# A change to a kernel

A Trainium2 kernel in raw Bass. Each change is traced through the code before it is run; then its result is given, and at the end why.

## The kernel

This version passes the check below. Parts that the changes do not touch are left out, as marked.

~~~python
from contextlib import ExitStack
import numpy as np
import concourse.bass as bass
from concourse import mybir
F32 = mybir.dt.float32
F32R = mybir.dt.float32r
I32 = mybir.dt.int32
U32 = mybir.dt.uint32
ALU = mybir.AluOpType
ACT = mybir.ActivationFunctionType
AX_X = mybir.AxisListType.X
B, TOK, D = 8, 112, 512
NT = B * TOK
HALF = NT // 2
KD = D // 128
P = 128
TILES = NT // P
HALF_TILES = TILES // 2
MOST_TILES = TILES - HALF_TILES
T = 375
# ... lines 21 to 32 left out
E = 16
CAP = 256
BLK = 128
# ... lines 36 to 43 left out
    of = []
# ... lines 45 to 53 left out
        def sb(name, shape, dt=F32):
            return ctx.enter_context(nc.sbuf_tensor(name, shape, dt))
        self.x = sb("x", [P, TILES, D])
        self.xn_buffer = sb("xn", [128, TILES, D])
        self.xn = self.xn_buffer[:, :, :]
        self.xnT = sb("xnT", [128, KD, NT])
        self.ident = sb("ident", [128, 128])
        self.ones = sb("ones", [128, 128])
        self.before = sb("before", [P, P])
        self.tanh_g = sb("tanh_g", [128, 8])
        self.raw_g = sb("raw_g", [128, 8])
        self.eps = sb("eps", [128, 1])
# ... lines 66 to 87 left out
        self.banks = ctx.enter_context(nc.psum_tensor("bank", [128, 8, 512], F32))
        self.bank = [self.banks[:, i, :] for i in range(8)]
        self.key_ids = sb("key_ids", [P, T])
        self.ids_i = sb("ids_i", [P, TILES], I32)
        self.stats = sb("stats", [P, TILES, 6])
        self.mv = sb("mv", [P, TILES, 2])
        self.sd = sb("sd", [P, TILES])
        self.rstd = sb("rstd", [P, TILES])
# ... lines 96 to 98 left out
        self.state_rows, self.gamma, self.beta = (
            ctx.enter_context(self.nc.sbuf_tensor(n, [rows, D], F32))
            for n, rows in (("state_rows", B), ("gamma", P), ("beta", P)))
        self.select = ctx.enter_context(self.nc.sbuf_tensor("select", [B, B, TOK], F32))
    def sems(self, stage, *names):
        own = [self.nc.alloc_semaphore(f"{stage}_{n}") for n in names]
        self.used += own
        return own
# ... lines 107 to 112 left out
        loaded, made, masked = s.sems("setup", "loaded", "made", "masked")
        iota_i = ctx.enter_context(nc.sbuf_tensor("iota_i", [P, T], I32))
        block = ctx.enter_context(nc.Block())
# ... lines 116 to 126 left out
        def _(act):
            act.wait_ge(loaded, 16 * 3)
            act.activation(s.tanh_g[:, :], s.raw_g[:, :], ACT.Tanh)
# ... lines 130 to 165 left out
    shape = [BLK, MAX_BLOCKS // CLEARS * D // BLK, BLK]
# ... lines 167 to 174 left out
        stats_done, mv_done, sd_done, rstd_done, norm_done, tr_done = s.sems(
            name, "stats_done", "mv_done", "sd_done", "rstd_done", "norm_done", "tr_done")
        copied = s.sems(name, "copied")[0]
        block = ctx.enter_context(nc.Block())
# ... lines 179 to 218 left out
class Measure:
    def __init__(self, s, stage):
        self.s = s
        self.stats_done, self.mv_done, self.sd_done = s.sems(stage, "measured", "aggregated", "early_sd_done")
    def stats(self, dve, b):
        s = self.s
        dve.bn_stats(s.stats[:, b, :], s.x[:, b, :]).then_inc(self.stats_done, 1)
    def aggregate(self, dve, b, count):
        s = self.s
        if count:
            dve.wait_ge(self.stats_done, count)
        dve.bn_aggr(s.mv[:, b, :], s.stats[:, b, :]).then_inc(self.mv_done, 1)
    def roots(self, act, before=0):
        s = self.s
        act.wait_ge(self.mv_done, before + TILES - 1)
        act.activation(s.sd[:, 0:TILES - 1], s.mv[:, 0:TILES - 1, 1], ACT.Sqrt, bias=s.eps[0:P, :]).then_inc(self.sd_done, 1)
    def inverses(self, dve):
        s = self.s
        dve.wait_ge(self.sd_done, 1)
        dve.reciprocal(s.rstd[:, 0:TILES - 1], s.sd[:, 0:TILES - 1])
def measured_layernorm_stage(nc, s, name, beside=None, gate_loaded=None, beside_pool=None):
    with ExitStack() as ctx:
        sd_done, rstd_done, norm_done, tr_done, copied, parts_done, parts_copied = s.sems(
            name, "sd_done", "rstd_done", "norm_done", "tr_done", "copied", "parts_done", "parts_copied")
        if gate_loaded:
            parts = ctx.enter_context(nc.sbuf_tensor(f"{name}_parts", [128, NT], F32))
        block = ctx.enter_context(nc.Block())
        @block.sync
        def _(sp):
            if beside:
                beside(sp)
        if beside_pool:
            @block.gpsimd
            def _(pool):
                beside_pool(pool)
# ... lines 254 to 267 left out
        def _(act):
            last = slice(TILES - 1, TILES)
            act.activation(s.sd[:, last], s.mv[:, last, 1], ACT.Sqrt, bias=s.eps[0:P, :]).then_inc(sd_done, 1)
            for b in range(TILES):
                act.wait_ge(tr_done, b + 1)
                act.activation(s.xnT[:, :, b * P:(b + 1) * P],
                               s.bank[b % 4][:, 0:KD * P].rearrange("p (k t) -> p k t", k=KD), ACT.Copy)\
                   .then_inc(copied, 1)
# ... lines 276 to 305 left out
def router_stage(nc, s, name, top_k, layer, softmax, eps, shared, ring, capacity=None):
    NB = most_blocks(top_k)
    width, func, biases = shared.width, shared.func, shared.biases
    chunks = chunks_of(width)
    FC = len(chunks)
    PIECES = 2 * FC
    with ExitStack() as ctx:
        def sb(n, shape, dt=F32):
            return ctx.enter_context(nc.sbuf_tensor(f"{name}_{n}", shape, dt))
# ... lines 315 to 320 left out
        wg, wu, wd = shared.w[0]
        acted = sb("acted", [128, 2, HALF])
        hT = sb("hT", [128, FC, NT])
# ... lines 324 to 336 left out
        shifted = sb("shifted", [P, TILES, E])
# ... lines 338 to 358 left out
        upto = sb("upto", [P, E])
# ... lines 360 to 371 left out
        block = ctx.enter_context(nc.Block())
# ... lines 373 to 641 left out
class Ring:
    def __init__(self, nc, ctx, s, name, dram, width, biases):
        def sb(n, shape, dt=F32):
            return ctx.enter_context(nc.sbuf_tensor(f"{name}_{n}", shape, dt))
        self.dram, self.width, self.biases = dram, width, biases
        self.wg = sb("wg", [128, 2, KD, width])
        self.wu = sb("wu", [128, 2, KD, width])
        self.wd = sb("wd", [128, 2, len(chunks_of(width)), D])
# ... lines 650 to 672 left out
class Shared:
    def __init__(self, nc, ctx, s, name, w_gate, w_up, w_down, width, func, biases=None):
        self.name, self.dram, self.width, self.func, self.biases = name, (w_gate, w_up, w_down), width, func, biases
        FC = len(chunks_of(width))
        self.w = [[ctx.enter_context(nc.sbuf_tensor(f"{name}_shared_{n}{i}", shape, F32))
                   for n, shape in (("g", [128, KD, width]), ("u", [128, KD, width]), ("d", [128, FC, D]))] for i in range(2)]
        self.loaded = s.sems(name, "shared0", "shared1")
        self.stored = s.sems(name, "stored0", "stored1")
# ... lines 681 to 698 left out
def pairs_less_one(eng, s, top_k):
    at = 3 * MAX_BLOCKS + E
    return eng.value_load(s.table[0:1, at:at + 1], min_val=1, max_val=most_blocks(top_k) // 2 - 1)
class StateRows:
    def __init__(self, nc, ctx, s, d):
        def sb(n, shape):
            return ctx.enter_context(nc.sbuf_tensor(f"l2a_{n}", shape, F32))
        self.s, self.d = s, d
        self.w_in_loaded, self.loaded, self.state_done, self.state_copied, self.rows_done, self.rows_copied = s.sems(
            "l2a", "w_in_loaded", "loaded", "state_done", "state_copied", "rows_done", "rows_copied")
        self.w_in = sb("w_in", [128, KD, D])
        self.w_out = sb("w_out", [128, KD, D])
        self.b_in = sb("b_in", [128, KD])
        self.b_out = sb("b_out", [B, D])
        self.b_in_sum = sb("b_in_sum", [128, KD])
        self.state = sb("state", [128, KD, B])
    def load(self, sp):
        s, d = self.s, self.d
        sp.dma_start(self.w_in[:, :, :], d["l2_w_inT"].rearrange("(k p) n -> p k n", p=128)).then_inc(self.w_in_loaded, 16)
        loads = ((self.b_in[:, :], d["l2_b_in"]),
                 (self.w_out[:, :, :], d["l2_w_outT"].rearrange("(k p) n -> p k n", p=128)),
                 (self.b_out[:, :], d["l2_b_out"].partition_broadcast(B)),
                 (s.gamma[:, :], d["l2_gamma"].partition_broadcast(P)),
                 (s.beta[:, :], d["l2_beta"].partition_broadcast(P)))
        for dst, src in loads:
            sp.dma_start(dst, src).then_inc(self.loaded, 16)
    def prepare(self, pool):
        s = self.s
        pool.tensor_copy(s.select[:, :, :], s.ident[0:B, 0:B].unsqueeze(2).to_broadcast([B, B, TOK]))
        pool.wait_ge(self.loaded, 5 * 16)
        for vector in (s.beta, s.gamma):
            pool.tensor_scalar(vector[:, :], vector[:, :], s.tanh_g[0:P, 2:3], None, ALU.mult)
    def state_product(self, pe):
        s = self.s
# ... lines 733 to 739 stand in the diff
        s = self.s
# ... lines 741 to 747 stand in the diff
        dve.wait_ge(self.loaded, 5 * 16)
        dve.tensor_scalar(self.b_in_sum[:, :], self.b_in[:, :], s.coef_sum[:, :], None, ALU.mult)\
           .then_inc(self.state_copied, 1)
# ... lines 751 to 768 stand in the diff
        g_done, u_done, act_done, h_done, y_done, y_added, extra, combined, outputs_stored = s.sems(
            name, "g_done", "u_done", "act_done", "h_done", "y_done", "y_added", "extra", "combined", "outputs_stored")
        of = Measure(s, name)
        spare = sb("spare", [128, 1])
        gathered = s.sems(name, *[f"gathered{j}" for j in range(DEPTH)])
        wg, wu, wd = shared.w[1]
        acted = sb("acted", [128, 2, HALF])
        hT = sb("hT", [128, FC, NT])
        if biases:
# ... lines 778 to 783 stand in the diff
            if biases:
                sp.dma_start(bg[:, :], biases[0][:, E + 1, :]).then_inc(extra, 16)
                sp.dma_start(bu[:, :], biases[1][:, E + 1, :]).then_inc(extra, 16)
            if state:
                sp.wait_ge(outputs_stored, 1)
                state.load(sp)
# ... lines 790 to 797 stand in the diff
                                        bass.IndirectOffsetOnAxis(ap=s.slots[:, k, b:b + 1], axis=0))\
# ... lines 799 to 808 stand in the diff
                for weight, out, done in ((wg, s.bank[2 * (q % 2)], g_done), (wu, s.bank[2 * (q % 2) + 1], u_done)):
                    for k in range(KD):
# ... lines 811 to 830 stand in the diff
            for v in range(2):
                act.wait_ge(shared.stored[v], pairs * 16 + 17)
            act.copy(spare[:, :], s.ones[:, 0:1]).then_inc(outputs_stored, 1)
            if biases:
                act.wait_ge(extra, 32)
            for q in range(PIECES):
                f0, fn = chunks[q % FC]
                act.wait_ge(g_done, q + 1)
                if q >= 2:
# ... lines 840 to 868 stand in the diff
                up = s.bank[2 * (q % 2) + 1][0:fn, 0:HALF]
                if biases:
                    dve.scalar_tensor_tensor(out=out, in0=up, scalar=bu[0:fn, c:c + 1], in1=acted[0:fn, q % 2, :],
# ... lines 872 to 901 stand in the diff
    with ExitStack() as ctx:
        def sb(n, shape, dt=F32):
            return ctx.enter_context(nc.sbuf_tensor(f"{name}_{n}", shape, dt))
        (ids_copied, tx_done, xT_copied, g_done, u_done, act_done,
         h_done, th_done, hT_copied, y_done, y_copied) = s.sems(
            name, "ids_copied", "tx_done", "xT_copied", "g_done",
            "u_done", "act_done", "h_done", "th_done", "hT_copied", "y_done", "y_copied")
        g_biased, u_biased = s.sems(name, "g_biased", "u_biased")
        w_loaded, d_loaded, xg_loaded, stored = ring.w_loaded, ring.d_loaded, ring.xg_loaded, shared.stored
        wg, wu, wd, bias_rows = ring.wg, ring.wu, ring.wd, ring.bias_rows
# ... lines 912 to 918 left out
        hT = sb("hT", [128, 2, FC, BLK])
        y = sb("y", [BLK, 2, D])
        bank_g, bank_u, bank_x, bank_h, bank_y = s.bank[0:2], s.bank[2:4], s.bank[4], s.bank[5], s.bank[6:8]
        block = ctx.enter_context(nc.Block())
# ... lines 923 to 956 left out
        def _(pe):
# ... lines 958 to 967 left out
            def look_up(n):
                return (pe.value_load(s.table[0:1, bass.ds(n, 1)], min_val=0, max_val=1),
                        [pe.value_load(s.table[0:1, bass.ds(n + (w + 1) * MAX_BLOCKS, 1)], min_val=1,
                                       max_val=1 + load_inc(layer) * E // 2) for w in range(2)])
# ... lines 972 to 983 left out
            def turn_h(n, v, m):
                pe.wait_ge(h_done, n + 3)
# ... lines 986 to 989 left out
            def down(n, v, m, entry):
# ... lines 991 to 995 left out
                for c, (f0, fn) in enumerate(chunks):
                    mm = pe.matmul(bank_y[v][:, :], hT[0:fn, v, c, :],
                                   wd[0:fn, bass.ds(at, 1), c, :].rearrange("p o f -> p (o f)"),
                                   start=(c == 0), stop=(c == FC - 1))
                mm.then_inc(y_done, 1)
            def first():
# ... lines 1002 to 1018 stand in the diff
        @block.scalar
        def _(act):
            act.sem_inc(xT_copied, 1)
            act.sem_inc(stored[0], 1)
# ... lines 1023 to 1028 left out
            def hidden(n, v, m):
                act.wait_ge(g_done if bias_rows is None else g_biased, n + 1)
                act.wait_ge(h_done, n + 1)
                gate = bank_g[v][:, 0:width] if bias_rows is None else biased_g[:, v, :]
                act.activation(acted[:, v, :], gate, func).then_inc(act_done, 1)
# ... lines 1034 to 1044 left out
            def last(n, v, m):
# ... lines 1046 to 1050 left out
        def _(dve):
# ... lines 1052 to 1061 left out
            def product(n, v, m):
# ... lines 1063 to 1076 left out
            def copy_hT(n, v, m):
                dve.wait_ge(th_done, n + 3)
                dve.wait_ge(y_done, n + 1)
                whole, rest = width // 128, width % 128
# ... lines 1081 to 1091 left out
            def last(n, v, m):
# ... lines 1093 to 1097 left out
def routed_ffn(nc, s, d, layer, top_k, width, func, softmax, eps, capacity=None, then_recurrence=False):
    dram = tuple(d[f"l{layer}_{n}"] for n in ("wg", "wu", "wd"))
    biases = tuple(d[f"l{layer}_{n}"] for n in ("bg", "bu", "bd")) if layer == 0 else None
    bias_rows = d["l0_bias_rows"] if layer == 0 else None
    with ExitStack() as own:
        shared = Shared(nc, own, s, f"f{layer}", *dram, width, func, biases)
        with ExitStack() as of_ring:
            gate_loaded = s.sems(f"r{layer}", "gate_loaded")[0]
# ... lines 1106 to 1110 left out
            measured_layernorm_stage(nc, s, f"ln{2 * layer + 1}", beside=loads, gate_loaded=gate_loaded)
            router_stage(nc, s, f"r{layer}", top_k, layer, softmax, eps, shared, ring, capacity)
            routed_blocks_stage(nc, s, f"f{layer}b", layer, top_k, ring, shared, width, func)
        if then_recurrence:
            s.recurrence_vectors(own)
# ... lines 1116 to 1122 stand in the diff
            return ctx.enter_context(nc.sbuf_tensor(f"l2s_{n}", shape, F32))
        self.s = s
        self.loaded, self.exp_done, self.step, self.summed = s.sems("l2s", "loaded", "exp_done", "step", "summed")
        self.decay = sb("decay", [128, 1])
        self.decay_exp = sb("decay_exp", [128, 1])
# ... lines 1128 to 1131 left out
        self.weighted = sb("weighted", [128, 2, T])
    def load(self, sp, d):
        sp.dma_start(self.decay[:, :], d["l2_decay"].partition_broadcast(128)).then_inc(self.loaded, 16)
    def exponential(self, act):
        act.wait_ge(self.loaded, 16)
        act.activation(self.decay_exp[:, :], self.decay[:, :], ACT.Exp, scale=-1.0).then_inc(self.exp_done, 1)
# ... lines 1138 to 1159 left out
class ProjectWeights:
    def __init__(self, nc, ctx, s):
        def sb(n, shape, dt=F32):
            return ctx.enter_context(nc.sbuf_tensor(f"l0w_{n}", shape, dt))
        self.loaded = s.sems("l0w", "loaded")[0]
# ... lines 1165 to 1175 left out
def latent_project_stage(nc, s, d, a, w):
    with ExitStack() as ctx:
        def sb(n, shape, dt=F32):
            return ctx.enter_context(nc.sbuf_tensor(f"l0p_{n}", shape, dt))
# ... lines 1180 to 1184 left out
        w_kvc, w_kr, w_dq, ids_i, loaded = w.kvc, w.kr, w.dq, w.ids, w.loaded
# ... lines 1186 to 1189 left out
        block = ctx.enter_context(nc.Block())
        @block.sync
        def _(sp):
            sums.load(sp, d)
            a.load_weights(sp, d, 0)
            clear_scratch(sp, s)
# ... lines 1196 to 1282 left out
        def sb(n, shape, dt=F32):
            return ctx.enter_context(nc.sbuf_tensor(f"l0a_{n}", shape, dt))
# ... lines 1285 to 1288 left out
        of = Measure(s, "l0a")
        w_uq, w_uk, w_uv, w_o, w_qr0, w_qr1, loaded = a.w_uq, a.w_uk, a.w_uv, a.w_o, a.w_qr0, a.w_qr1, a.w_loaded
# ... lines 1291 to 1305 left out
        block = ctx.enter_context(nc.Block())
# ... lines 1307 to 1317 left out
        def _(sp):
            with sp.Fori(1, NG) as g:
                sp.wait_ge(w_done, g * W_DONE - W_DONE + 2 + GH)
                a.load_weights(sp, d, g)
# ... lines 1322 to 1506 left out
            def add(g, i):
                dve.wait_ge(y_done, g * TILES + i + 1)
                dve.wait_ge(y_added, 1 + g * TILES + i)
                dve.scalar_tensor_tensor(out=s.x[:, i, :], in0=s.bank[7][:, :],
                                         scalar=s.tanh_g[:, 0:1], in1=s.x[:, i, :],
                                         op0=ALU.mult, op1=ALU.add).then_inc(y_added, 1)
            def measure(g, b):
                dve.wait_ge(y_added, 1 + g * TILES + b + 1)
                dve.memset(spare[:, :], 0.0)
                of.stats(dve, b)
            def aggregate(g, b):
                dve.wait_ge(of.stats_done, g * TILES + b + 1)
                dve.memset(spare[:, :], 0.0)
                of.aggregate(dve, b, 0)
# ... lines 1521 to 1542 left out
        def sb(n, shape):
            return ctx.enter_context(nc.sbuf_tensor(f"l1w_{n}", shape, F32))
# ... lines 1545 to 1563 left out
def heads_attention_stage(nc, s, d, w):
    N = NG * B
    VB = 128
    with ExitStack() as ctx:
        def sb(n, shape, dt=F32):
            return ctx.enter_context(nc.sbuf_tensor(f"l1a_{n}", shape, dt))
# ... lines 1570 to 1574 left out
        of = Measure(s, "l1a")
# ... lines 1576 to 1589 left out
        block = ctx.enter_context(nc.Block())
# ... lines 1591 to 1618 left out
        def _(pool):
            pool.wait_ge(const, 64)
            pool.tensor_scalar(b_o[:, :], b_o[:, :], s.tanh_g[:, 1:2], None, ALU.mult).then_inc(o_added, 1)
            pool.wait_ge(o_added, 1)
            for b in range(TILES):
                pool.tensor_tensor(s.x[:, b, :], s.x[:, b, :], b_o[:, :], ALU.add).then_inc(o_added, 1)
# ... lines 1625 to 1724 left out
        def _(act):
# ... lines 1726 to 1743 left out
            def divide(i, j):
                act.wait_ge(inv_done, i + 1)
                act.activation(p[:, i % 2, j, :], p[:, i % 2, j, :], ACT.Copy,
                               scale=inv[:, i % 2, j:j + 1]).then_inc(p_done, 1)
# ... lines 1748 to 1773 left out
        def _(dve):
# ... lines 1775 to 1800 left out
            def add(i):
# ... lines 1802 to 1805 left out
                dve.wait_ge(y_done, m + 1)
                if m >= TILES:
                    dve.wait_ge(y_added, m - TILES + 1)
                else:
                    dve.wait_ge(o_added, t + 2)
                dve.scalar_tensor_tensor(out=s.x[:, t, :], in0=s.bank[7][:, :],
                                         scalar=s.tanh_g[:, 1:2], in1=s.x[:, t, :],
                                         op0=ALU.mult, op1=ALU.add).then_inc(y_added, 1)
                if i >= (NG - 1) * B:
                    dve.wait_ge(y_added, m + 1)
                    of.stats(dve, t)
                    of.aggregate(dve, t, t + 1)
            for i in range(N + 1):
# ... lines 1819 to 1823 left out
                if i < N:
                    invert(i)
                    add_value_bias(i)
                if i:
# ... lines 1828 to 1920 stand in the diff
        self.matrices = [ctx.enter_context(nc.sbuf_tensor(f"l3w_{n}", [128, KD, D], F32)) for n in "qkvo"]
    def load(self, sp, d):
        for dst, n, loaded in zip(self.matrices, "qkvo", self.loaded):
            sp.dma_start(dst[:, :, :], d[f"l3_w_{n}T"].rearrange("(k p) n -> p k n", p=128)).then_inc(loaded, 16)
def cache_attention_stage(nc, s, d, w, t):
    with ExitStack() as ctx:
        def sb(n, shape, dt=F32):
            return ctx.enter_context(nc.sbuf_tensor(f"l3a_{n}", shape, dt))
        (v_loaded0, v_loaded1, qk_done, qk_copied, vn_done, vn_copied, s_done, max_done, shift, e_done,
         inv_done, p_done, pt_done, pt_copied, zt_done, zt_copied, y_done, y_added) = s.sems(
# ... lines 1931 to 1933 left out
        of = Measure(s, "l3a")
# ... lines 1935 to 1952 left out
        block = ctx.enter_context(nc.Block())
# ... lines 1954 to 2118 left out
class Below:
    def __init__(self, nc, ctx, s, t):
        self.t = t
        self.done, self.tern_done = s.sems("f3", "below_done", "tern_done")
        self.rows = ctx.enter_context(nc.sbuf_tensor("f3_below", [128, 2, D], F32))
# ... lines 2124 to 2132 left out
def ternary_ffn_stage(nc, s, d, t, less):
    UNIT = 3
# ... lines 2135 to 2137 left out
    PIECES = 2 * L3_CHUNKS
    with ExitStack() as ctx:
        def sb(n, shape, dt=F32):
            return ctx.enter_context(nc.sbuf_tensor(f"f3_{n}", shape, dt))
        xhi_done, xlo_done, g_done, u_done, act_done, h_done, hi_done, lo_done, y_done, y_added = s.sems(
            "f3", "xhi_done", "xlo_done", "g_done", "u_done", "act_done", "h_done", "hi_done",
            "lo_done", "y_done", "y_added")
# ... lines 2145 to 2149 left out
        hT = sb("hT", [128, 2, 2, UNIT, NT], F32R)
        block = ctx.enter_context(nc.Block())
# ... lines 2152 to 2154 left out
        def _(sp):
            for c in range(RAWS, L3_CHUNKS):
                sp.wait_ge(tern_done, 3 * (c - RAWS + 1))
                t.load(sp, d, c)
        @block.gpsimd
        def _(pool):
            for i in range(2, 3 * L3_CHUNKS):
                less.make(pool, i)
# ... lines 2163 to 2247 left out
            def add(u):
                for b in range(TILES):
                    dve.wait_ge(y_done, u * TILES + b + 1)
                    if u:
                        dve.wait_ge(y_added, (u - 1) * TILES + b + 1)
                    dve.scalar_tensor_tensor(out=s.x[:, b, :], in0=s.bank[4 + (u * TILES + b) % 4][0:P, :],
                                             scalar=t.output_scale[0:P, :], in1=s.x[:, b, :],
                                             op0=ALU.mult, op1=ALU.add).then_inc(y_added, 1)
# ... lines 2256 to 2272 left out
        block = ctx.enter_context(nc.Block())
        @block.sync
        def _(sp):
            sp.dma_start(out.rearrange("b t d -> (b t) d").rearrange("(n p) d -> p n d", p=P), s.x[:, :, :]).then_inc(stored, 16)
            sp.wait_ge(stored, 16)
class Latent:
    def __init__(self, nc, ctx, s):
        def sb(name, shape):
            return ctx.enter_context(nc.sbuf_tensor(f"l0_{name}", shape, F32))
# ... lines 2282 to 2307 left out
    def __init__(self, nc, ctx):
        def sb(name, shape):
            return ctx.enter_context(nc.sbuf_tensor(f"l3_{name}", shape, F32))
        self.magnitudes = sb("magnitudes", [128, 3, L3_CHUNKS])
        self.total = sb("total", [128, 3])
        self.scale = sb("scale", [128, 3])
        self.half = sb("half", [128, 6])
        self.output_scale = sb("output_scale", [128, 1])
    def raws(self, nc, ctx, s):
        self.raw = ctx.enter_context(nc.sbuf_tensor("l3_raw", [128, RAWS, 3, D], F32))
        self.loaded = s.sems("l3", *[f"raw_loaded{j}" for j in range(RAWS)])
# ... lines 2319 to 2429 left out
def kernel(**inputs):
# ... lines 2431 to 2434 left out
    dram = {k[3:]: nc.dram_tensor(k, v.shape, mybir.dt.from_np(v.dtype), kind="ExternalInput").ap()
# ... lines 2436 to 2439 left out
~~~

## The check

Each version is built for the chip and then run in the instruction-level simulator with its race detector on. The run must end, and the outputs must be finite and agree with the reference within bounds. A version can fail by a data race, a semaphore race, a deadlock, NaN or inf, wrong values, a read of memory that it has not written, or a refusal by the build. The simulator fills memory that was never written with NaN and refuses most reads of bytes that still belong to an earlier tile.

## Change 1, to the kernel above

~~~diff
--- before.py
+++ after.py
@@ -733,7 +733,7 @@
         pe.wait_ge(self.w_in_loaded, 16)
         for m in range(KD):
             for k in range(KD):
-                mm = pe.matmul(s.bank[4][:, m * B:(m + 1) * B], self.w_in[:, k, m * 128:(m + 1) * 128],
+                mm = pe.matmul(s.bank[7][:, m * B:(m + 1) * B], self.w_in[:, k, m * 128:(m + 1) * 128],
                                s.ctx_sums[:, k, :], start=(k == 0), stop=(k == KD - 1))
         mm.then_inc(self.state_done, 1)
     def rows_product(self, pe):
@@ -741,7 +741,7 @@
         pe.wait_ge(self.loaded, 5 * 16)
         pe.wait_ge(self.state_copied, KD + 1)
         for k in range(KD):
-            mm = pe.matmul(s.bank[5][0:B, :], self.state[:, k, :], self.w_out[:, k, :], start=(k == 0), stop=(k == KD - 1))
+            mm = pe.matmul(s.bank[7][0:B, :], self.state[:, k, :], self.w_out[:, k, :], start=(k == 0), stop=(k == KD - 1))
         mm.then_inc(self.rows_done, 1)
     def copy_state(self, dve):
         s = self.s
@@ -751,18 +751,21 @@
         dve.wait_ge(self.state_copied, 1)
         dve.wait_ge(self.state_done, 1)
         for m in range(KD):
-            dve.tensor_scalar(self.state[:, m, :], s.bank[4][:, m * B:(m + 1) * B], self.b_in_sum[:, m:m + 1], 1.0 / T,
+            dve.tensor_scalar(self.state[:, m, :], s.bank[7][:, m * B:(m + 1) * B], self.b_in_sum[:, m:m + 1], 1.0 / T,
                               ALU.add, ALU.mult).then_inc(self.state_copied, 1)
     def copy_rows(self, dve):
         s = self.s
         dve.wait_ge(self.rows_done, 1)
-        dve.tensor_tensor(s.state_rows[:, :], s.bank[5][0:B, :], self.b_out[:, :], ALU.add).then_inc(self.rows_copied, 1)
+        dve.tensor_tensor(s.state_rows[:, :], s.bank[7][0:B, :], self.b_out[:, :], ALU.add).then_inc(self.rows_copied, 1)
 def combine_stage(nc, s, name, shared, layer, top_k, d=None):
     width, func, biases = shared.width, shared.func, shared.biases
     chunks = chunks_of(width)
     FC = len(chunks)
     PIECES = 2 * FC
     DEPTH = 8
+    BANKS = 3 if d else 4
+    gathers = [(k, b) for tiles in (range(HALF_TILES), range(HALF_TILES, TILES)) for k in range(top_k) for b in tiles]
+    last_of = {b: j for j, (k, b) in enumerate(gathers)}
     with ExitStack() as ctx:
         def sb(n, shape, dt=F32):
             return ctx.enter_context(nc.sbuf_tensor(f"{name}_{n}", shape, dt))
@@ -778,6 +781,7 @@
             bg, bu = sb("bg", [128, FC]), sb("bu", [128, FC])
         rows = sb("rows", [P, DEPTH, D])
         state = StateRows(nc, ctx, s, d) if d else None
+        recurrence = Recurrence(nc, ctx, s, of) if d else None
         block = ctx.enter_context(nc.Block())
         @block.sync
         def _(sp):
@@ -790,8 +794,7 @@
         @block.gpsimd
         def _(pool):
             pool.wait_ge(outputs_stored, 1)
-            for j in range(top_k * TILES):
-                k, b = j // TILES, j % TILES
+            for j, (k, b) in enumerate(gathers):
                 if j >= DEPTH:
                     pool.wait_ge(combined, j - DEPTH + 1)
                 pool.indirect_dma_start(rows[:, j % DEPTH, :], None, s.slot_rows,
@@ -799,10 +802,11 @@
                     .then_inc(gathered[j % DEPTH], 16)
             if state:
                 state.prepare(pool)
+                recurrence.shift_and_weigh(pool)
         @block.tensor
         def _(pe):
             pe.wait_ge(shared.loaded[1], 16 * 4)
-            for q in range(PIECES):
+            def piece(q):
                 half, (f0, fn) = q // FC, chunks[q % FC]
                 if q >= 2:
                     pe.wait_ge(h_done, q - 1)
@@ -811,20 +815,36 @@
                         mm = pe.matmul(out[0:fn, 0:HALF], weight[:, k, f0:f0 + fn],
                                        s.xnT[:, k, half * HALF:(half + 1) * HALF], start=(k == 0), stop=(k == KD - 1))
                     mm.then_inc(done, 1)
+            def product(b):
+                pe.wait_ge(h_done, FC if b < HALF_TILES else PIECES)
+                if b >= BANKS:
+                    pe.wait_ge(y_added, b - BANKS + 1)
+                for c, (f0, fn) in enumerate(chunks):
+                    mm = pe.matmul(s.bank[4 + b % BANKS][0:P, :], hT[0:fn, c, b * P:(b + 1) * P], wd[0:fn, c, :],
+                                   start=(c == 0), stop=(c == FC - 1))
+                mm.then_inc(y_done, 1)
+            for q in range(FC + 1):
+                piece(q)
                 if state and q == 2:
                     state.state_product(pe)
+            for b in range(HALF_TILES):
+                product(b)
+            for q in range(FC + 1, PIECES):
+                piece(q)
                 if state and q == 4:
                     state.rows_product(pe)
             if state:
                 pe.wait_ge(state.rows_copied, 1)
-            for b in range(TILES):
-                pe.wait_ge(h_done, FC if b < HALF_TILES else 2 * FC)
-                if b >= 4:
-                    pe.wait_ge(y_added, b - 3)
-                for c, (f0, fn) in enumerate(chunks):
-                    mm = pe.matmul(s.bank[4 + b % 4][0:P, :], hT[0:fn, c, b * P:(b + 1) * P], wd[0:fn, c, :],
-                                   start=(c == 0), stop=(c == FC - 1))
-                mm.then_inc(y_done, 1)
+                pe.wait_ge(h_done, PIECES - 1)
+                recurrence.spread_row(pe, 0)
+                recurrence.spread_row(pe, 1)
+            for b in range(HALF_TILES, TILES):
+                product(b)
+                if state and b < HALF_TILES + 2:
+                    recurrence.spread_row(pe, b - 1)
+            if state:
+                for b in range(HALF_TILES + 1, TILES):
+                    recurrence.spread_row(pe, b)
         @block.scalar
         def _(act):
             pairs = pairs_less_one(act, s, top_k)
@@ -840,29 +860,42 @@
                     act.wait_ge(h_done, q - 1)
                 kind = dict(bias=bg[0:fn, q % FC:q % FC + 1]) if biases else {}
                 act.activation(acted[0:fn, q % 2, :], s.bank[2 * (q % 2)][0:fn, 0:HALF], func, **kind).then_inc(act_done, 1)
-            of.roots(act)
+            if recurrence:
+                recurrence.scale(act)
+            else:
+                of.roots(act)
         @block.vector
         def _(dve):
-            added = [0]
-            def combine_some(upto, own=0):
-                if own:
-                    dve.wait_ge(y_added, own)
-                for j in range(added[0], min(upto, top_k * TILES)):
-                    k, b = j // TILES, j % TILES
+            added, own, measured = [0], [0], [0]
+            def share(pieces, products):
+                columns = 2 * KD * HALF * pieces + FC * D * products
+                return min(len(gathers), len(gathers) * columns //
+                           (2 * KD * HALF * PIECES + FC * D * (HALF_TILES if state else TILES)))
+            def combine_some(upto):
+                for j in range(added[0], upto):
+                    k, b = gathers[j]
                     dve.wait_ge(gathered[j % DEPTH], 16 * (j // DEPTH + 1))
-                    if j >= TILES:
-                        dve.wait_ge(combined, j - TILES + 1)
+                    group = HALF_TILES if b < HALF_TILES else MOST_TILES
+                    if k:
+                        dve.wait_ge(combined, j - group + 1)
+                    if b < own[0]:
+                        dve.wait_ge(y_added, b + 1)
                     dve.scalar_tensor_tensor(out=s.x[:, b, :], in0=rows[:, j % DEPTH, :],
                                              scalar=s.weights[:, b, k:k + 1], in1=s.x[:, b, :],
                                              op0=ALU.mult, op1=ALU.add).then_inc(combined, 1)
                     added[0] += 1
-            if biases:
-                dve.wait_ge(extra, 32)
-            combine_some(2)
-            for q in range(PIECES):
+                    measure()
+            def measure():
+                b = measured[0]
+                while b < own[0] and last_of[b] < added[0]:
+                    dve.wait_ge(combined, last_of[b] + 1)
+                    dve.wait_ge(y_added, b + 1)
+                    of.stats(dve, b)
+                    of.aggregate(dve, b, b + 1)
+                    b += 1
+                measured[0] = b
+            def hidden(q):
                 half, c, (f0, fn) = q // FC, q % FC, chunks[q % FC]
-                if state and q == 5:
-                    state.copy_rows(dve)
                 dve.wait_ge(u_done, q + 1)
                 dve.wait_ge(act_done, q + 1)
                 out = hT[0:fn, c, half * HALF:(half + 1) * HALF]
@@ -872,30 +905,135 @@
                                              op0=ALU.add, op1=ALU.mult).then_inc(h_done, 1)
                 else:
                     dve.tensor_tensor(out, up, acted[0:fn, q % 2, :], ALU.mult).then_inc(h_done, 1)
+            def add(b):
+                dve.wait_ge(y_done, b + 1)
+                dve.wait_ge(combined, added[0])
+                dve.scalar_tensor_tensor(out=s.x[:, b, :], in0=s.bank[4 + b % BANKS][0:P, :],
+                                         scalar=s.tanh_g[0:P, 4 + layer:5 + layer], in1=s.x[:, b, :],
+                                         op0=ALU.mult, op1=ALU.add).then_inc(y_added, 1)
+                own[0] += 1
+                measure()
+            if biases:
+                dve.wait_ge(extra, 32)
+            for q in range(FC + 1):
+                hidden(q)
                 if state and q == 3:
                     state.copy_state(dve)
-                combine_some(2 + 4 * (q + 1))
-            measured = [0]
-            def measure(own):
-                ready = min(own, added[0] - (top_k - 1) * TILES)
-                tiles = range(measured[0], ready)
-                for b in tiles:
-                    dve.wait_ge(combined, (top_k - 1) * TILES + b + 1)
-                    dve.wait_ge(y_added, b + 1)
-                    of.stats(dve, b)
-                for b in tiles:
-                    of.aggregate(dve, b, b + 1)
-                measured[0] = max(measured[0], ready)
-            rest = top_k * TILES - added[0]
-            for b in range(TILES):
-                dve.wait_ge(y_done, b + 1)
-                dve.wait_ge(combined, added[0])
-                dve.scalar_tensor_tensor(out=s.x[:, b, :], in0=s.bank[4 + b % 4][0:P, :],
-                                         scalar=s.tanh_g[0:P, 4 + layer:5 + layer], in1=s.x[:, b, :],
-                                         op0=ALU.mult, op1=ALU.add).then_inc(y_added, 1)
-                combine_some(top_k * TILES - rest + (b + 1) * rest // TILES, own=b + 1)
-                measure(b + 1)
+                combine_some(share(q + 1, 0))
+            for b in range(HALF_TILES):
+                add(b)
+                combine_some(share(FC + 1, b + 1))
+            for q in range(FC + 1, PIECES):
+                hidden(q)
+                if state and q == 4:
+                    state.copy_rows(dve)
+                combine_some(share(q + 1, HALF_TILES))
+            if recurrence:
+                recurrence.add_and_measure(dve, add)
+                return
+            for b in range(HALF_TILES, TILES):
+                add(b)
+                combine_some(share(PIECES, b + 1))
             of.inverses(dve)
+class Recurrence:
+    GROUPS = (slice(0, 3), slice(3, 5), slice(5, 7))
+    def __init__(self, nc, ctx, s, of_x):
+        def sb(n, shape):
+            return ctx.enter_context(nc.sbuf_tensor(f"l2r_{n}", shape, F32))
+        self.s, self.of_x, self.of = s, of_x, Measure(s, "l2r")
+        (self.beta_added, self.spread, self.own_sd_done, self.own_rstd_done, self.x_scaled, self.x_normed, self.row_added,
+         self.stats_done, self.mv_done, self.sd_done, self.rstd_done, self.shifted, self.normed, self.weighted,
+         self.finished) = s.sems(
+            "l2r", "beta_added", "spread", "own_sd_done", "own_rstd_done", "x_scaled", "x_normed", "row_added",
+            "stats_done", "mv_done", "sd_done", "rstd_done", "shifted", "normed", "weighted", "finished")
+        self.shift = sb("shift", [P, TILES])
+        self.own_shift = sb("own_shift", [P, TILES])
+        self.own_sd = sb("own_sd", [P, TILES])
+        self.rstd = sb("rstd", [P, TILES])
+        self.mv = sb("mv", [P, TILES, 2])
+    def spread_row(self, pe, b):
+        s = self.s
+        if b >= 4:
+            pe.wait_ge(self.row_added, b - 3)
+        select = s.select[:, :, :].rearrange("r b t -> r (b t)")
+        pe.matmul(s.bank[b % 4][0:P, :], select[:, b * P:(b + 1) * P], s.state_rows[:, :], start=True, stop=True)\
+          .then_inc(self.spread, 1)
+    def shift_and_weigh(self, pool):
+        s = self.s
+        for n in range(TILES + 3):
+            if n < TILES:
+                pool.wait_ge(self.x_normed, n + 1)
+                pool.tensor_tensor(s.x[:, n, :], s.x[:, n, :], s.beta[:, :], ALU.add).then_inc(self.beta_added, 1)
+            if n >= 3:
+                b = n - 3
+                pool.wait_ge(self.normed, b + 1)
+                pool.tensor_tensor(s.xn[:, b, :], s.xn[:, b, :], s.gamma[:, :], ALU.mult).then_inc(self.weighted, 1)
+    def own_root(self, act, group):
+        s, of = self.s, self.GROUPS[group]
+        act.wait_ge(self.of_x.mv_done, of.stop)
+        act.activation(self.own_sd[:, of], s.mv[:, of, 1], ACT.Sqrt, bias=s.eps[0:P, :]).then_inc(self.own_sd_done, 1)
+    def own_inverse(self, dve, group):
+        s, of = self.s, self.GROUPS[group]
+        dve.wait_ge(self.own_sd_done, group + 1)
+        dve.reciprocal(s.rstd[:, of], self.own_sd[:, of]).then_inc(self.own_rstd_done, 1)
+        dve.wait_ge(self.own_rstd_done, group + 1)
+        dve.scalar_tensor_tensor(out=self.own_shift[:, of], in0=s.mv[:, of, 0], scalar=-1.0, in1=s.rstd[:, of],
+                                 op0=ALU.mult, op1=ALU.mult).then_inc(self.x_scaled, 1)
+    def scale(self, act):
+        s = self.s
+        self.own_root(act, 0)
+        for n in range(TILES + 3):
+            if n < TILES:
+                act.wait_ge(self.x_scaled, 1 if n < 3 else 2 if n < 5 else 3)
+                act.activation(s.xn[:, n, :], s.x[:, n, :], ACT.Identity, bias=self.own_shift[:, n:n + 1],
+                               scale=s.rstd[:, n:n + 1]).then_inc(self.x_normed, 1)
+            if n in (2, 4):
+                self.own_root(act, n // 2)
+            if 2 <= n < TILES + 2:
+                b = n - 2
+                act.wait_ge(self.mv_done, b + 1)
+                act.activation(s.sd[:, b:b + 1], self.mv[:, b, 1:2], ACT.Sqrt, bias=s.eps[0:P, :]).then_inc(self.sd_done, 1)
+            if n >= 3:
+                b = n - 3
+                act.wait_ge(self.shifted, b + 1)
+                act.activation(s.xn[:, b, :], s.xn[:, b, :], ACT.Identity, bias=self.shift[:, b:b + 1],
+                               scale=self.rstd[:, b:b + 1]).then_inc(self.normed, 1)
+        self.of.roots(act)
+    def add_and_measure(self, dve, add_product):
+        s, of = self.s, self.of
+        self.own_inverse(dve, 0)
+        for n in range(TILES + 5):
+            if n < TILES:
+                dve.wait_ge(self.x_normed, n + 1)
+                dve.wait_ge(self.spread, n + 1)
+                dve.tensor_tensor(s.xn[:, n, :], s.xn[:, n, :], s.bank[n % 4][0:P, :], ALU.add).then_inc(self.row_added, 1)
+            if n in (2, 4):
+                self.own_inverse(dve, n // 2)
+            if 2 <= n < TILES + 2:
+                b = n - 2
+                dve.wait_ge(self.sd_done, b + 1)
+                dve.reciprocal(self.rstd[:, b:b + 1], s.sd[:, b:b + 1]).then_inc(self.rstd_done, 1)
+                dve.wait_ge(self.rstd_done, b + 1)
+                dve.scalar_tensor_tensor(out=self.shift[:, b:b + 1], in0=self.mv[:, b, 0:1], scalar=-1.0,
+                                         in1=self.rstd[:, b:b + 1], op0=ALU.mult, op1=ALU.mult).then_inc(self.shifted, 1)
+            if n >= 5:
+                b = n - 5
+                dve.wait_ge(self.weighted, b + 1)
+                dve.wait_ge(self.beta_added, b + 1)
+                dve.tensor_tensor(s.x[:, b, :], s.x[:, b, :], s.xn[:, b, :], ALU.add).then_inc(self.finished, 1)
+            if n < TILES:
+                dve.wait_ge(self.row_added, n + 1)
+                dve.bn_stats(s.stats[:, n, :], s.xn[:, n, :]).then_inc(self.stats_done, 1)
+                dve.wait_ge(self.stats_done, n + 1)
+                dve.bn_aggr(self.mv[:, n, :], s.stats[:, n, :]).then_inc(self.mv_done, 1)
+            if n < MOST_TILES:
+                add_product(HALF_TILES + n)
+            if n >= 5:
+                b = n - 5
+                dve.wait_ge(self.finished, b + 1)
+                of.stats(dve, b)
+                of.aggregate(dve, b, b + 1)
+        of.inverses(dve)
 def routed_blocks_stage(nc, s, name, layer, top_k, ring, shared, width, func):
     chunks = chunks_of(width)
     FC = len(chunks)
@@ -1002,17 +1140,23 @@
                 turn_x(0, 0, 0)
                 gate_up(0, 0, 0, look_up(0))
                 turn_x(1, 1, 0)
+            of_odd = []
             def step(n, v, m):
-                now, before = look_up(n), look_up(n - 1)
+                now = look_up(n)
                 turn_h(n - 1, 1 - v, m)
                 gate_up(n, v, m, now)
                 turn_x(n + 1, 1 - v, m + v)
+                if v:
+                    of_odd.append(now)
+                    before = look_up(n - 1)
+                else:
+                    before = of_odd.pop()
                 down(n - 1, 1 - v, m, before)
             def last(n, v, m):
-                now, before = look_up(n), look_up(n - 1)
+                now = look_up(n)
                 turn_h(n - 1, 1 - v, m)
                 gate_up(n, v, m, now)
-                down(n - 1, 1 - v, m, before)
+                down(n - 1, 1 - v, m, look_up(n - 1))
                 turn_h(n, v, m)
                 down(n, v, m, now)
             over_blocks(pe, first, step, last)
@@ -1116,7 +1260,6 @@
         combine_stage(nc, s, f"f{layer}c", shared, layer, top_k, d if then_recurrence else None)
         if then_recurrence:
             s.clear_semaphores()
-            recurrence_stage(nc, s)
 class DecayedSums:
     def __init__(self, nc, ctx, s):
         def sb(n, shape):
@@ -1828,93 +1971,6 @@
                     copy_mix(i - 1)
             add(N - 1)
             of.inverses(dve)
-def recurrence_stage(nc, s):
-    with ExitStack() as ctx:
-        def sb(n, shape):
-            return ctx.enter_context(nc.sbuf_tensor(f"l2r_{n}", shape, F32))
-        (beta_added, spread, x_scaled, x_normed, row_added, stats_done, mv_done, sd_done, rstd_done,
-         shifted, normed, weighted, finished) = s.sems(
-            "l2r", "beta_added", "spread", "x_scaled", "x_normed", "row_added", "stats_done",
-            "mv_done", "sd_done", "rstd_done", "shifted", "normed", "weighted", "finished")
-        of = Measure(s, "l2r")
-        shift = sb("shift", [P, TILES])
-        own_shift = sb("own_shift", [P, TILES])
-        rstd = sb("rstd", [P, TILES])
-        mv = sb("mv", [P, TILES, 2])
-        block = ctx.enter_context(nc.Block())
-        @block.gpsimd
-        def _(pool):
-            for n in range(TILES + 3):
-                if n < TILES:
-                    pool.wait_ge(x_normed, n + 1)
-                    pool.tensor_tensor(s.x[:, n, :], s.x[:, n, :], s.beta[:, :], ALU.add).then_inc(beta_added, 1)
-                if n >= 3:
-                    b = n - 3
-                    pool.wait_ge(normed, b + 1)
-                    pool.tensor_tensor(s.xn[:, b, :], s.xn[:, b, :], s.gamma[:, :], ALU.mult).then_inc(weighted, 1)
-        @block.tensor
-        def _(pe):
-            select = s.select[:, :, :].rearrange("r b t -> r (b t)")
-            for b in range(TILES):
-                if b >= 4:
-                    pe.wait_ge(row_added, b - 3)
-                pe.matmul(s.bank[b % 4][0:P, :], select[:, b * P:(b + 1) * P], s.state_rows[:, :], start=True, stop=True)\
-                  .then_inc(spread, 1)
-        @block.scalar
-        def _(act):
-            last = slice(TILES - 1, TILES)
-            act.activation(s.sd[:, last], s.mv[:, last, 1], ACT.Sqrt, bias=s.eps[0:P, :]).then_inc(sd_done, 1)
-            act.wait_ge(x_scaled, 3)
-            for n in range(TILES + 3):
-                if n < TILES:
-                    act.activation(s.xn[:, n, :], s.x[:, n, :], ACT.Identity, bias=own_shift[:, n:n + 1],
-                                   scale=s.rstd[:, n:n + 1]).then_inc(x_normed, 1)
-                if 2 <= n < TILES + 2:
-                    b = n - 2
-                    act.wait_ge(mv_done, b + 1)
-                    act.activation(s.sd[:, b:b + 1], mv[:, b, 1:2], ACT.Sqrt, bias=s.eps[0:P, :]).then_inc(sd_done, 1)
-                if n >= 3:
-                    b = n - 3
-                    act.wait_ge(shifted, b + 1)
-                    act.activation(s.xn[:, b, :], s.xn[:, b, :], ACT.Identity, bias=shift[:, b:b + 1],
-                                   scale=rstd[:, b:b + 1]).then_inc(normed, 1)
-            of.roots(act)
-        @block.vector
-        def _(dve):
-            last = slice(TILES - 1, TILES)
-            dve.wait_ge(sd_done, 1)
-            dve.reciprocal(s.rstd[:, last], s.sd[:, last]).then_inc(x_scaled, 1)
-            dve.wait_ge(x_scaled, 1)
-            dve.scalar_tensor_tensor(out=own_shift[:, :], in0=s.mv[:, :, 0], scalar=-1.0, in1=s.rstd[:, :],
-                                     op0=ALU.mult, op1=ALU.mult).then_inc(x_scaled, 2)
-            for n in range(TILES + 5):
-                if n < TILES:
-                    dve.wait_ge(x_normed, n + 1)
-                    dve.wait_ge(spread, n + 1)
-                    dve.tensor_tensor(s.xn[:, n, :], s.xn[:, n, :], s.bank[n % 4][0:P, :], ALU.add).then_inc(row_added, 1)
-                if 2 <= n < TILES + 2:
-                    b = n - 2
-                    dve.wait_ge(sd_done, b + 2)
-                    dve.reciprocal(rstd[:, b:b + 1], s.sd[:, b:b + 1]).then_inc(rstd_done, 1)
-                    dve.wait_ge(rstd_done, b + 1)
-                    dve.scalar_tensor_tensor(out=shift[:, b:b + 1], in0=mv[:, b, 0:1], scalar=-1.0,
-                                             in1=rstd[:, b:b + 1], op0=ALU.mult, op1=ALU.mult).then_inc(shifted, 1)
-                if n >= 5:
-                    b = n - 5
-                    dve.wait_ge(weighted, b + 1)
-                    dve.wait_ge(beta_added, b + 1)
-                    dve.tensor_tensor(s.x[:, b, :], s.x[:, b, :], s.xn[:, b, :], ALU.add).then_inc(finished, 1)
-                if n < TILES:
-                    dve.wait_ge(row_added, n + 1)
-                    dve.bn_stats(s.stats[:, n, :], s.xn[:, n, :]).then_inc(stats_done, 1)
-                    dve.wait_ge(stats_done, n + 1)
-                    dve.bn_aggr(mv[:, n, :], s.stats[:, n, :]).then_inc(mv_done, 1)
-                if n >= 5:
-                    b = n - 5
-                    dve.wait_ge(finished, b + 1)
-                    of.stats(dve, b)
-                    of.aggregate(dve, b, b + 1)
-            of.inverses(dve)
 class CacheWeights:
     def __init__(self, nc, ctx, s):
         self.loaded = s.sems("l3w", *[f"{n}_loaded" for n in "qkvo"])
~~~

### Trace

1. The diff, in order.
   - `state_product`, `rows_product`, `copy_state`, `copy_rows`: banks 4 and 5 become bank 7.
   - `combine_stage`: `BANKS` is 3 or 4, with a new `gathers` order and `last_of`. A `Recurrence` object adds five small SBUF tensors and fifteen semaphores.
   - Pool: gathers in the new order, then `state.prepare(pool)`, then `recurrence.shift_and_weigh(pool)` in the same block.
   - PE: pieces and products are interleaved, and the `spread_row` matmuls into banks 0 to 3 now come here.
   - ACT: `recurrence.scale`. DVE: `share`, `combine_some`, `measure`, `hidden`, `add`, `add_and_measure`.
   - `routed_blocks_stage`: `look_up(n - 1)` is moved or saved in `of_odd`.
   - `recurrence_stage` and its call are removed, and its block boundary goes with them.

2. Bank 7. With `d`, products use `4 + b % 3`, so banks 4, 5, 6. The state product fills bank 7, and `copy_state` reads it and raises `state_copied` to KD + 1 = 5. `rows_product` waits `state_copied, KD + 1` before overwriting. `copy_rows` waits `rows_done`. Bank 7 is closed by those waits.

3. Piece hooks. NT = 896, TILES = 7, HALF_TILES = 3, MOST_TILES = 4, HALF = 448. `q == 3` stands in `range(FC + 1)` and `q == 4` in `range(FC + 1, PIECES)`, so both are met when FC = 3. The width is left out; the old hook at q == 5 needs FC of at least 3. With FC = 3, the first loop is q = 0..3 and the second q = 4, 5.

4. Does the early product read unfinished hT? Tiles 0..2 cover columns 0 to 383, within the first 448, and `h_done >= FC` covers them. Tile 3 covers 384 to 511, crosses the middle, and waits `h_done, PIECES`. Product 3 returns to bank 4 after `y_added >= 1`, product 6 returns to bank 4 after `y_added >= 4`. These reads are ordered.

5. Combine counts. The first group has 3 tiles and the second 4. For k > 0 the previous update of the same tile is `group` places back in `gathers`, and `wait_ge(combined, j - group + 1)` names it. At j = 3 with k = 1, b = 0 the wait is 1. An own addition to that tile is covered by `y_added, b + 1`. `add` waits `combined, added[0]`. At the last hidden piece, `share(6, 3)` equals `len(gathers)` when state is set, so nothing is left over.

6. Could the recurrence loop deadlock? `own_root(0)` waits mv_done 3, met by the three adds and all combines. DVE n = 0 needs x_normed 1 and spread 1, and PE issues spreads 0 and 1 before product 3. DVE n = 2 needs spread 3, behind product 3. DVE n = 3 needs spread 4, behind product 4, with no blocked condition. `own_inverse(1)` at n = 2 needs mv_done 5, met by adds of tiles 3 and 4 at n = 0 and 1. Group 2 at n = 4 needs mv_done 7, met by adds at n = 2 and 3. Product 6 needs y_added 4, given by the add at n = 0. PE spread 4 waits row_added 1 and spread 6 waits 3. The cycle does not close.

7. Banks 0 to 3 in `spread_row`. Piece 4 used banks 0 and 1, piece 5 used 2 and 3. `pe.wait_ge(h_done, PIECES - 1)` = 5 shows `hidden(4)` done, and that waited act_done 5, so banks 0 and 1 are free. Spreads 2 and 3 follow product 3, which waited h_done 6. Closed.

8. Who orders the other operands of `spread_row`? It reads `s.select` and `s.state_rows`. The latter comes from `copy_rows`, and PE waits `state.rows_copied, 1`. `s.select` is written in `prepare`: `pool.tensor_copy(s.select[:, :, :], s.ident[0:B, 0:B]...)`, with no `then_inc`. Earlier the matmul lay in another stage behind the block end; now it is in the same block.

9. A possible indirect edge from Pool to PE is tested. PE waits before spread 0 are shared.loaded, h_done, w_in_loaded, loaded, state_copied, y_added, rows_copied.
   - `loaded` is raised by the sync queue's DMAs.
   - The others come from DVE, or from loads.
   - DVE waits on `gathered`, but those gathers are issued before `prepare`, so their completion says nothing of the copy after them.
   - ACT waits on Pool nowhere before this.
   - Pool's first increment after `prepare` is `beta_added`, which needs x_normed 1 and is waited only at DVE n = 5.
   So no chain leads from the select write to the read in spread 0. The overview page of the Trainium skill says engines run in parallel and synchronize only through semaphores.

10. The neighbours on Pool are checked too. `prepare` multiplies `s.beta` and `s.gamma` in place without an increment, and `shift_and_weigh` reads them on the same engine. Its waits, `x_normed` and `normed`, come from ACT and do not witness the scaling. Elsewhere the code guards this case: `b_o` is scaled with `then_inc(o_added, 1)` followed by `pool.wait_ge(o_added, 1)`. The Trainium skill's GPSIMD page warns of stale reads across different cores; here each core reads its own partitions, so this one is weaker on silicon, though it is also an unwitnessed read after write.

11. The remaining places. `of_odd`: odd n appends `now` and even n pops the preceding block's entry; the order of steps inside `over_blocks` is left out. For odd n a fresh look-up of n - 1 gives the same entry. The s.mv overwrites at n >= 5 follow `own_inverse(2)` at n = 4. The new operands are SBUF for Pool, and one PSUM input for DVE.

12. Weighing. The missing edge on `s.select` exists on every schedule, whichever engine comes first in time. With an early Pool the values would even be right, but the race detector works on order. Were Pool late, the read would find bytes that Pool's copy has not yet written. Because gathers finish well before the last piece, the write probably precedes in time, so the report is expected as a race rather than a refused read.

Verdict before the run: it fails with a data race (chance of passing: 5 in 100).

### Result

The version failed with a data race.

~~~text
RaceCondition: Single-core race (core 0)
READ(select) without proper synchronization with prior op WRITE(select) which is Pool instruction #274, but this READ is only synchronized with Pool instructions through #245.
Prior Instruction I-9428 :  PL TensorCopy out=[dt.float32@select_set:[[896, 8], [1, 896]]] in=[dt.float32@ident_set:[[128, 8], [1, 8], [0, 112]]] 
Current Instruction I-9552 :  PE Matmult wait:S[f1c_h_done]>=5 out=[dt.float32@bank_set:[[4096, 128], [1, 512]]] in=[dt.float32@state_rows_set:[[512, 8], [1, 512]], dt.float32@select_set:[[896, 8], [1, 128]]] start_tensor_calc=True stop_tensor_calc=True tile_size=(32, 128) tile_position=(0, 0)  update:S[l2r_spread]++1
~~~

## Trying a fix

Steps 8 and 9 found it: I-9428, Pool #274, is the copy into `select`, I-9552 the first `spread_row` matmul, whose wait for `f1c_h_done` 5 reaches only Pool #245. A Pool increment with a PE wait is owed; the in-place scaling of step 10 needs its own wait.

~~~diff
--- before.py
+++ after.py
@@ -705,6 +705,7 @@
             return ctx.enter_context(nc.sbuf_tensor(f"l2a_{n}", shape, F32))
         self.s, self.d = s, d
-        self.w_in_loaded, self.loaded, self.state_done, self.state_copied, self.rows_done, self.rows_copied = s.sems(
-            "l2a", "w_in_loaded", "loaded", "state_done", "state_copied", "rows_done", "rows_copied")
+        (self.w_in_loaded, self.loaded, self.state_done, self.state_copied, self.rows_done, self.rows_copied,
+         self.prepared) = s.sems(
+            "l2a", "w_in_loaded", "loaded", "state_done", "state_copied", "rows_done", "rows_copied", "prepared")
         self.w_in = sb("w_in", [128, KD, D])
         self.w_out = sb("w_out", [128, KD, D])
@@ -725,8 +726,11 @@
     def prepare(self, pool):
         s = self.s
-        pool.tensor_copy(s.select[:, :, :], s.ident[0:B, 0:B].unsqueeze(2).to_broadcast([B, B, TOK]))
+        pool.tensor_copy(s.select[:, :, :], s.ident[0:B, 0:B].unsqueeze(2).to_broadcast([B, B, TOK]))\
+            .then_inc(self.prepared, 1)
         pool.wait_ge(self.loaded, 5 * 16)
         for vector in (s.beta, s.gamma):
-            pool.tensor_scalar(vector[:, :], vector[:, :], s.tanh_g[0:P, 2:3], None, ALU.mult)
+            pool.tensor_scalar(vector[:, :], vector[:, :], s.tanh_g[0:P, 2:3], None, ALU.mult)\
+                .then_inc(self.prepared, 1)
+        pool.wait_ge(self.prepared, 3)
     def state_product(self, pe):
         s = self.s
@@ -836,4 +840,5 @@
             if state:
                 pe.wait_ge(state.rows_copied, 1)
+                pe.wait_ge(state.prepared, 3)
                 pe.wait_ge(h_done, PIECES - 1)
                 recurrence.spread_row(pe, 0)
~~~

`prepared` reaches 3 after the copy and both scalings, and both waits ask for that final count. No cycle appears: every piece is issued before PE waits, so DVE can finish the combines that Pool's gathers need. One more semaphore must fit a total that is not printed. The recurrence loop never ran past spread 0, so a hidden second fault is possible, although its waits on `s.stats`, `s.mv` and banks 0 to 3 recount cleanly. Chance of passing: 86 in 100.

The patched version passed the check.

The run confirms that the patched version passes; it was not run on a chip. The patch cures the fault and keeps the merged block. PE's wait for 3 also covers the two scalings, which no `spread_row` reads; the ordered copy needs only the first increment. What it gives up is a possible overlap of spread 0 with the scalings. Pool's own wait, for step 10's neighbours, was not run alone and is not proven needed.

## Why change 1 failed

The deciding rule is the Trainium skill's architecture overview: engines run in parallel and synchronize only through semaphores. Before the change the block end between `combine_stage` and `recurrence_stage` ordered the copy before its reader; inside one block nothing took its place.

A chip is exposed too: Pool reaches the copy only after its last gathers, and none of PE's waits covers it, so PE could read `select` before it is written (not run).

The trace in hindsight. The forecast before the first run was right. Steps 8 and 9 decided it, naming the copy without `then_inc` and finding no chain from Pool to spread 0.

Step 1 counts fifteen semaphores for `Recurrence`; its `Measure(s, "l2r")` allocates three more, so there are eighteen. Step 9 lists "y_added" among PE's waits before spread 0. That is false: with BANKS = 3, products 0 to 2 take no such wait, and the first is at product 3, after spreads 0 and 1. It also says `beta_added` is "waited only at DVE n = 5"; the wait stands at every n from 5 to 11.

Step 3 took FC = 3 from the hooks, because the width is left out; the message's 5 for `PIECES - 1` confirms it. Step 12's early end of the gathers is a guess. Step 11 leaves `over_blocks` open; the patched version passed with `of_odd` unchanged. The unwitnessed scalings of step 10 were named in no message; the patched version orders them with `pool.wait_ge(self.prepared, 3)`.

To carry over. When a stage is merged into the block before it, list every buffer that the old block end handed to another engine and find the chain of increments and waits that now carries each one, including setup copies that never raised a semaphore.
